# A change to a kernel

A Trainium2 kernel in raw Bass. Each change is traced through the code before it is run; then its result is given, and at the end why.

## The inputs

From the reference program:

~~~python
kernel_name = 'mk_adaln_ffn_d4_seqx_r8_ef7d70'
~~~

The reference program's inputs, by name, type and shape:

~~~text
x: float32 [4, 256, 256]
fside_BxSxS_0: float32 [4, 256, 256]
cond_512: float32 [4, 64]
L0_cond_w: float32 [256]
L0_cond_u: float32 [256]
L0_ffn_router_w: float32 [16, 256]
L0_ffn_w_gate: float32 [16, 256, 176]
L0_ffn_w_up: float32 [16, 256, 176]
L0_ffn_w_down: float32 [16, 176, 256]
L0_ffn_sh_gate: float32 [256, 704]
L0_ffn_sh_up: float32 [256, 704]
L0_ffn_sh_down: float32 [704, 256]
L0_ffn_sh_gate_w: float32 [256, 1]
L1_cond_w: float32 [256]
L1_cond_u: float32 [256]
L1_ffn_W_gate: float32 [16, 256]
L1_ffn_W_qkv: float32 [768, 256]
L2_cond_w: float32 [256]
L2_cond_u: float32 [256]
L2_ffn_weight: bfloat16 [256, 256]
L2_ffn_bias: bfloat16 [256]
L3_cond_w: float32 [256]
L3_cond_u: float32 [256]
L3_ffn_wg: float32 [256, 8]
L3_ffn_w1: float32 [8, 128, 256]
L3_ffn_w2: float32 [8, 256, 128]
~~~

## The kernel

This version passes the check below. Parts that the changes do not touch are left out, as marked.

~~~python
from contextlib import ExitStack
import numpy as np
import concourse.bass as bass
from concourse import mybir
from concourse.alu_op_type import AluOpType as ALU
F32 = mybir.dt.float32
F32R = mybir.dt.float32r
BF16 = mybir.dt.bfloat16
FP8 = mybir.dt.float8e4
ACT = mybir.ActivationFunctionType
AX = mybir.AxisListType
P = 128
LAYERS = 4
B, T, C, TE = 4, 256, 256, 64
N = B * T
CH = C // P
COLS = CH * N
HB = CH * B
PAIR = 2 * T
PAIRS = HB // 2
PAIR_ORDER = (0, 2, 1, 3)
Q4 = 512
TILES = N // P
E0, I_MOE, I_SH, K0 = 16, 176, 704, 4
GATES = E0 + 1
ROWS0 = E0 * I_MOE + I_SH
CHUNKS = -(-ROWS0 // (2 * P)) * 2
WCOLS = 2 * CH * P + C
RAWCOLS = WCOLS + P
HEADS, HD = 16, 16
E3, H3, K3 = 8, 128, 4
LEAD3 = 4
HID3 = 3
ACT3 = LEAD3 + 2
REP = 4
HROWS = REP * HD
VGAP = 3 * HD
VW = 3 * VGAP + 2 * HD
GROUPS = 6
PCOLS = GROUPS * Q4
BLOCKS = 2 * B
CAP = 30.0
LOW = -3.0e38
def at_least(eng, sem, value):
    if isinstance(value, int) and value <= 0:
        return
    eng.wait_ge(sem, value)
def build(nc, a, out):
    ctx = ExitStack()
    with ctx:
        def sb(name, shape, dt=F32):
            return ctx.enter_context(nc.sbuf_tensor(name, shape, dt))
        def sem(name):
            return ctx.enter_context(nc.semaphore(name))
        bank = [ctx.enter_context(nc.psum_tensor(f"bank{i}", [P, Q4], F32)) for i in range(8)]
# ... lines 56 to 75 left out
        EP = E0 + 8
# ... lines 77 to 85 left out
        ident = sb("ident", [P, P])
# ... lines 87 to 106 left out
        def sb0(name, shape, dt=F32):
            return own0.enter_context(nc.sbuf_tensor(name, shape, dt))
# ... lines 109 to 126 left out
        def sb1(name, shape, dt=F32):
            return own1.enter_context(nc.sbuf_tensor(name, shape, dt))
# ... lines 129 to 138 left out
        nmx = sb1("nmx", [P, 2, 2, 2, HEADS // 2], F32R)
        nmx_t = sb1("nmx_t", [2 * HEADS, 2, P])
# ... lines 141 to 145 left out
        def sb2(name, shape, dt=F32):
            return own2.enter_context(nc.sbuf_tensor(name, shape, dt))
# ... lines 148 to 155 left out
        act3 = sb2("act3", [P, ACT3, Q4])
        hid3 = sb2("hid3", [P, HID3, Q4])
        hid3_hi = sb2("hid3_hi", [P, HID3, Q4], F32R)
        hid3_lo = sb2("hid3_lo", [P, HID3, Q4], F32R)
# ... lines 160 to 174 left out
        v_zero = sem("v_zero")
# ... lines 176 to 224 left out
        c_kv = sem("c_kv")
# ... lines 226 to 230 left out
        t_kt = sem("t_kt")
        c_kt = sem("c_kt")
        t_a = sem("t_a")
        v_nmax = sem("v_nmax")
        v_nmx = sem("v_nmx")
        t_nmx = sem("t_nmx")
        c_nmx = sem("c_nmx")
        d_nmx = [sem("d_nmx0"), sem("d_nmx1")]
# ... lines 239 to 255 left out
        t_cb3 = sem("t_cb3")
        c_act3 = sem("c_act3")
        v_h3 = sem("v_h3")
        c_h3 = sem("c_h3")
        v_h3lo = sem("v_h3lo")
        t_d3 = sem("t_d3")
        block = ctx.enter_context(nc.Block())
        HALF_IT = CHUNKS // 2
        def seq(buf, col, n=T):
            return buf[:, bass.ds(col, n)] if not isinstance(col, int) else buf[:, col:col + n]
        def mixed(l, col, n):
            return mix[:, bass.ds(l * COLS + col, n)]
        def forward(v, l, p, st, den, j):
            src, fw, done = (ek, df, v_dscan) if den else (ekv, nf, v_nscan)
            d = decay_c[:, bass.ds(l * HB + p * 2 + j, 1)].to_broadcast([P, T])
            v.tensor_tensor_scan(out=fw[:, st, j * T:(j + 1) * T], data0=d, data1=src[:, p * PAIR + j * T:p * PAIR + (j + 1) * T],
                                 initial=0.0, op0=ALU.mult, op1=ALU.add).then_inc(done, 1)
        def backward(v, l, p, st, den, j):
            src, bw, done = (ek, db, v_dscan) if den else (ekv, nb, v_nscan)
            d = decay_c[:, bass.ds(l * HB + p * 2 + j, 1)].to_broadcast([P, T - 1])
            data = src[:, p * PAIR + j * T:p * PAIR + (j + 1) * T]
            rev = slice((j + 1) * T - 2, j * T - 1 if j else None, -1)
            v.tensor_tensor_scan(out=bw[:, st, rev], data0=data[:, T - 1:0:-1], data1=d,
                                 initial=0.0, op0=ALU.add, op1=ALU.mult).then_inc(done, 1)
        def scans(v, l, p, st, den):
            for j in range(2):
                forward(v, l, p, st, den, j)
                backward(v, l, p, st, den, j)
        def guard_den(v, st, part):
            cut = slice(part * T, (part + 1) * T)
            v.tensor_scalar(out=df[:, st, cut], in0=df[:, st, cut], scalar1=1e-8, scalar2=None,
                            op0=ALU.max).then_inc(v_guard, 1)
        def invert_den(v, st, part, quarter, k):
            cut = slice(part * T + quarter * P, part * T + (quarter + 1) * P)
            v.wait_ge(v_guard, 2 * k + part + 1)
            v.reciprocal(df[:, st, cut], df[:, st, cut]).then_inc(v_den, 1)
        def finish_mix(v, l, p, st, num):
            for j in range(2):
                cut = slice(j * T, (j + 1) * T)
                v.scalar_tensor_tensor(out=mixed(l, p * PAIR + j * T, T), in0=num[:, cut],
                                       scalar=tmul_c[:, p * 2 + j:p * 2 + j + 1], in1=df[:, st, cut],
                                       op0=ALU.mult, op1=ALU.mult).then_inc(v_mix, 1)
        def pool_dkv(g, l, p, st):
            g.tensor_tensor(out=dkv[:, st, :], in0=mixed(l, p * PAIR, PAIR), in1=f[:, p * PAIR:(p + 1) * PAIR],
                            op=ALU.mult).then_inc(p_dkv, 1)
        def pool_sums(g, l, p, st, k):
            g.wait_ge(v_dscan, 4 * (k + 1))
            g.tensor_tensor(out=df[:, st, :], in0=df[:, st, :], in1=db[:, st, :], op=ALU.add).then_inc(p_dsum, 1)
            g.wait_ge(c_ek, 2)
            g.wait_ge(p_dsum, k + 1)
            g.tensor_tensor(out=df[:, st, :], in0=df[:, st, :], in1=mixed(l, p * PAIR, PAIR), op=ALU.add).then_inc(p_den, 1)
            g.wait_ge(v_nscan, 4 * (k + 1))
            g.tensor_tensor(out=nf[:, st, :], in0=nf[:, st, :], in1=nb[:, st, :], op=ALU.add).then_inc(p_nsum, 1)
            g.wait_ge(p_nsum, k - PAIRS + 1)
            g.tensor_tensor(out=nf[:, st, :], in0=nf[:, st, :], in1=dkv[:, st, :], op=ALU.add).then_inc(p_num, 1)
        def chunk(i):
            return slice(PAIR_ORDER[i] * Q4, (PAIR_ORDER[i] + 1) * Q4)
        def of_batch(buf, b, layer=0):
            return buf[:, layer * COLS:(layer + 1) * COLS].rearrange("p (h n) -> p h n", h=CH)[:, :, b * T:(b + 1) * T]
        def halves(buf):
            return buf.rearrange("p (h n) -> p h n", h=CH)
        def sigmoid_of(c, l, i):
            c.wait_ge(v_x, (i + 1) if l == 1 else 4 + TILES + i + 1)
            c.wait_ge(s_ready, 4 * l + i - 1)
            c.activation(sig[:, i % 2, :], x[:, chunk(i)], ACT.Sigmoid).then_inc(c_sig, 1)
        def high_of(c, l, i):
            c.wait_ge(s_ready, 4 * l + i + 1)
            c.activation(s_hi[:, chunk(i)], s[:, chunk(i)], ACT.Copy).then_inc(c_shi, 1)
        R0 = 33
        R3 = R0 + 9
        ALIST = [[(r, m, nm) for m in range(0, 8, nm) for r in range(2)] for nm in (4, 2)]
        BLIST = [(kc, r, m, nm) for kc, nm in ((0, 2), (1, 4)) for m in range(0, 4, nm) for r in range(2)]
        AHEAD = 3
        ASTEPS = [[[0], [1], [2], [3], [], []], [[0, 1], [2, 3], [4], [5], [6], [7]]]
        EARLY = {5: [(0, gi) for gi in range(4)], 6: [(1, gi) for gi in range(4)], 7: [(1, gi) for gi in range(4, 8)]}
        def a_before(t):
            return sum(len(ALIST[i % 2]) for i in range(t))
        def p_at(buf, k, kc, r, m, nm):
            w = T if kc == 0 else P
            at = (0 if kc == 0 else 8 * T) + (r * 4 + m) * w
            return buf[k % 2][:, at:at + nm * w]
        COND_STEPS = {1: (("add", 0), ("add", 1), ("product", 0), ("product", 1), ("add", 2), ("low", 0),
                          ("add", 3), ("low", 1), ("product", 2), ("product", 3), ("low", 2), ("low", 3)),
                      3: (("add", 0), ("add", 1), ("product", 0), ("product", 1), ("add", 2), ("add", 3),
                          ("product", 2), ("product", 3), ("low", 0), ("low", 1), ("low", 2), ("low", 3))}
        def cond_dve(v, l, add):
            for step, i in COND_STEPS[l]:
                if step == "add":
                    add(i)
                elif step == "product":
                    v.wait_ge(c_sig, 4 * l + i + 1)
                    v.wait_ge(v_mix, 8 * l + 8)
                    if l == 3:
                        v.wait_ge(v_xq, 4)
                    v.tensor_tensor(out=s[:, chunk(i)], in0=sig[:, i % 2, :],
                                    in1=mix[:, l * COLS + chunk(i).start:l * COLS + chunk(i).stop], op=ALU.mult).then_inc(s_ready, 1)
                else:
                    v.wait_ge(c_shi, (4 if l == 1 else 8) + i + 1)
                    v.tensor_tensor(out=s_lo[:, chunk(i)], in0=s[:, chunk(i)], in1=s_hi[:, chunk(i)].bitcast(F32),
                                    op=ALU.subtract).then_inc(v_slo, 1)
        @block.sync
        def _(sp):
# ... lines 358 to 379 left out
            for t in range(TILES):
                sp.wait_ge(c_nmx, t + 1)
                for r in range(2):
                    at = r * HROWS + (REP - 1) * HD
                    sp.dma_start(qs[at:at + 2, :, t * P:(t + 1) * P].bitcast(F32),
                                 nmx_t[r * HEADS:(r + 1) * HEADS, t % 2, :]).then_inc(d_nmx[t % 2], 16)
            for i, q in enumerate(PAIR_ORDER):
                sp.wait_ge(v_x, 4 + TILES + 4 + i + 1)
# ... lines 388 to 391 left out
        def _(c):
# ... lines 393 to 407 left out
            for k, p in enumerate(PAIR_ORDER):
                cut = slice(p * PAIR, (p + 1) * PAIR)
                c.wait_ge(s_ready, k + 1)
                c.activation(s_hi[:, cut], s[:, cut], ACT.Copy).then_inc(c_shi, 1)
            c.wait_ge(d_raw[0], 16)
            c.activation(whi[0][:, :], raw[:, 0, :], ACT.Copy).then_inc(c_whi, 1)
            def exp_euk(l):
                c.wait_ge(v_cap, 2 * CH + 2 * l)
                c.activation(mixed(l, 0, COLS), mixed(l, 0, COLS), ACT.Exp).then_inc(c_euk, 1)
# ... lines 417 to 423 left out
            def body(i, first, last):
                for n in range(4):
                    ch, hf = n // 2, n % 2
                    if last and n == 1:
                        c.wait_ge(d_w1, 32)
                        c.activation(wq_hi[:, :, :], w1raw[:, :, 0:C], ACT.Copy).then_inc(c_w1, 1)
                        c.activation(wkv_hi[:, :, :], w1raw[:, :, C:3 * C], ACT.Copy).then_inc(c_w1, 1)
                    c.wait_ge(t_g, 4 * i + n + 1)
                    at_least(c, v_up, 4 * i + n - 1)
                    c.activation(sil[:, hf, :], bank[4][:, :], ACT.Silu).then_inc(c_sil, 1)
                    if first and n == 0:
                        for j in range(2):
                            c.wait_ge(t_rtr, j + 1)
                            c.activation(gate_t[:, j * Q4:(j + 1) * Q4], bank[7 - j][0:2 * GATES, :], ACT.Copy).then_inc(c_gate, 1)
                    if hf == 0 and not (last and ch == 1):
                        at_least(c, t_down, 4 * i + 2 * ch)
                        c.wait_ge(d_raw[1 - ch], 16 * (i + 1 + ch))
                        c.activation(whi[1 - ch][:, :], raw[:, 1 - ch, :], ACT.Copy).then_inc(c_whi, 1)
                    c.wait_ge(v_hid, 4 * i + n + 1)
                    at_least(c, t_down, 4 * i + n - 1)
                    c.activation(hid_hi[:, hf, :], hid[:, hf, :], ACT.Copy).then_inc(c_hhi, 1)
            body(0, True, False)
            with c.Fori(1, HALF_IT - 1) as i:
                body(i, False, False)
            body(HALF_IT - 1, False, True)
            for i in range(5):
                if i < 4:
                    sigmoid_of(c, 1, i)
                if i >= 1:
                    high_of(c, 1, i - 1)
            for n in range(4):
                if n == 2:
                    c.wait_ge(v_r, R0 + 2)
                    c.activation(prob[:, :, 0:HEADS], prob[:, :, 0:HEADS], ACT.Exp).then_inc(c_r, 1)
                c.wait_ge(t_qc, n + 1)
                c.activation(qc_hi[:, n % 2, (n // 2) * Q4:(n // 2 + 1) * Q4], bank[5 + n % 2][:, :], ACT.Copy).then_inc(c_qc, 1)
            def key_copy(t):
                c.wait_ge(t_kt, t + 1)
                c.activation(keys_t[:, t * P:(t + 1) * P], bank[6 + t % 2][:, 0:P], ACT.Copy).then_inc(c_kt, 1)
            for t in range(TILES + 3):
                if t < TILES:
                    c.wait_ge(t_kv, t + 1)
                    at_least(c, v_red, t - 1)
                    c.activation(kvs[:, t % 2, :], bank[t % 2][:, :], ACT.Copy).then_inc(c_kv, 1)
                if 1 <= t <= TILES:
                    u = t - 1
                    for j in range(2):
                        c.wait_ge(t_qs, 2 * u + j + 1)
                        c.activation(qs[:, u % 4 * 2 + j, (u // 4) * Q4:(u // 4 + 1) * Q4], bank[2 + j][:, :], ACT.Copy).then_inc(c_qs, 1)
                if t >= 3:
                    key_copy(t - 3)
            def maxima(t):
                c.wait_ge(t_nmx, t + 1)
                at_least(c, d_nmx[t % 2], 32 * (t // 2))
                c.activation(nmx_t[:, t % 2, :], bank[6][0:2 * HEADS, 0:P], ACT.Copy).then_inc(c_nmx, 1)
            for t in range(AHEAD):
                maxima(t)
            for k in range(BLOCKS):
                for gi in range(GROUPS):
                    g = k * GROUPS + gi
                    c.wait_ge(t_b, g + 1)
                    kc, r, m, nm = BLIST[gi]
                    at_least(c, t_pv, k - 1)
                    c.activation(p_at(pexp, k, kc, r, m, nm), bank[2 + g % 2][:, :], ACT.Exp, scale=HD ** -0.5).then_inc(c_p, 1)
                    if gi == 1 and k >= 1 and k + AHEAD - 1 < TILES:
                        maxima(k + AHEAD - 1)
            for b in range(B):
                c.wait_ge(v_x, 4 + 2 * b + 2)
                c.wait_ge(s_ready, 8 + b - 1)
                c.activation(halves(sig[:, b % 2, :]), of_batch(x, b), ACT.Sigmoid).then_inc(c_sig, 1)
            c.wait_ge(d_w3, 32)
            c.activation(w3a_hi[:, :, :], w3a_raw, ACT.Copy).then_inc(c_w3, 1)
            c.activation(w3b_hi[:, :, :], w3b_raw, ACT.Copy).then_inc(c_w3, 1)
            def layer2_out(i):
                c.wait_ge(t_l2, i + 1)
                at_least(c, v_y2b, i - 1)
                c.activation(y2a[:, i % 2, :], bank[PAIR_ORDER[i]][:, :], ACT.Copy, scale=scale2[:, 0:1]).then_inc(c_y2, 1)
            layer2_out(0)
            layer2_out(1)
            for i in range(4):
                sigmoid_of(c, 3, i)
                if i < 2:
                    layer2_out(i + 2)
# ... lines 507 to 510 left out
            def hidden3(n):
                c.wait_ge(t_h3, n + 1)
                at_least(c, v_h3, n - ACT3 + 1)
                c.activation(act3[:, n % ACT3, :], bank[4 + n % 2][:, :], ACT.Relu).then_inc(c_act3, 1)
            c.wait_ge(v_r, R3 + 3)
            c.activation(prob[:, :, 0:E3], prob[:, :, 0:E3], ACT.Exp).then_inc(c_r, 1)
            for n in range(LEAD3 - 1):
                hidden3(n)
            for j in range(2):
                c.wait_ge(t_rtr, 2 + j + 1)
                c.activation(gate3_t[:, j * Q4:(j + 1) * Q4], bank[7 - j][0:2 * E3, :], ACT.Copy).then_inc(c_gate, 1)
            hidden3(LEAD3 - 1)
            for n in range(2 * E3):
                if n + LEAD3 < 2 * E3:
                    hidden3(n + LEAD3)
                c.wait_ge(v_h3, n + 1)
                at_least(c, t_d3, n - HID3 + 1)
                c.activation(hid3_hi[:, n % HID3, :], hid3[:, n % HID3, :], ACT.Copy).then_inc(c_h3, 1)
        @block.vector
        def _(v):
            v.wait_ge(d_small, 48)
            v.tensor_reduce(out=tsum[:, :], in_=temb[:, :, :], op=ALU.add, axis=AX.X).then_inc(v_tf, 1)
            v.memset(db[:, :, T - 1::T], 0.0).then_inc(v_zero, 1)
            v.memset(nb[:, :, T - 1::T], 0.0).then_inc(v_zero, 1)
            def cap(h):
                cut = slice(h * N, (h + 1) * N)
                v.wait_ge(d_f[h], 16)
                v.tensor_scalar(out=ek[:, cut], in0=f[:, cut], scalar1=CAP, scalar2=None, op0=ALU.min).then_inc(v_cap, 1)
                v.tensor_scalar(out=mix[:, cut], in0=f[:, cut], scalar1=ucol[:, 0, h:h + 1], scalar2=CAP,
                                op0=ALU.add, op1=ALU.min).then_inc(v_cap, 1)
            cap(0)
            v.wait_ge(c_tf, 1)
            v.tensor_scalar(out=tdecay[:, :], in0=tf[:, :], scalar1=0.5, scalar2=0.5, op0=ALU.mult, op1=ALU.add).then_inc(v_tf, 1)
            for h in range(CH):
                v.tensor_scalar(out=tmul[:, h, :], in0=tf[:, :], scalar1=0.2, scalar2=0.8, op0=ALU.mult, op1=ALU.add).then_inc(v_tf, 1)
            v.wait_ge(c_tf, 3)
            v.wait_ge(v_tf, 4)
            for b in range(B):
                v.tensor_scalar(out=decay[:, :, :, b], in0=wdec[:, :, :], scalar1=tdecay[:, b:b + 1], scalar2=None,
                                op0=ALU.mult).then_inc(v_tf, 1)
            v.wait_ge(v_tf, 8)
            def product(k):
                cut = chunk(k)
                v.wait_ge(v_mix, 2 * k + 2)
                v.wait_ge(c_sig, k + 1)
                v.tensor_tensor(out=s[:, cut], in0=s[:, cut], in1=mix[:, cut], op=ALU.mult).then_inc(s_ready, 1)
            for k in range(PAIRS + 1):
                st = (k - 1) % 2
# ... lines 559 to 589 left out
            v.tensor_tensor(out=s_lo[:, COLS - PAIR:COLS], in0=s[:, COLS - PAIR:COLS], in1=s_hi[:, COLS - PAIR:COLS].bitcast(F32),
                            op=ALU.subtract).then_inc(v_slo, 1)
            v.wait_ge(t_rout, 1)
            lg = bank[7][:, :].rearrange("p (t e) -> p t e", t=TILES)[:, :, 0:E0]
            v.tensor_reduce(out=rmax[:, :], in_=lg, op=ALU.max, axis=AX.X).then_inc(v_r, 1)
            v.wait_ge(v_r, 1)
            v.tensor_tensor(out=prob[:, :, 0:E0], in0=lg, in1=rmax[:, :].unsqueeze(2).to_broadcast([P, TILES, E0]),
                            op=ALU.subtract).then_inc(v_r, 1)
            v.memset(prob[:, :, E0:EP], -1.0).then_inc(v_r, 1)
            v.wait_ge(c_r, 1)
# ... lines 600 to 603 left out
            v.tensor_tensor(out=prob[:, :, 0:E0], in0=prob[:, :, 0:E0],
                            in1=rsum[:, :].unsqueeze(2).to_broadcast([P, TILES, E0]), op=ALU.mult).then_inc(v_r, 1)
            v.wait_ge(v_r, 6)
            W = E0 + 8 - K0
# ... lines 608 to 620 left out
            v.reciprocal(rsum[:, :], rsum[:, :]).then_inc(v_r, 1)
            v.tensor_tensor(out=prob[:, :, 0:E0], in0=prob[:, :, 0:E0], in1=repl[:, :, 0:E0], op=ALU.mult).then_inc(v_r, 1)
            v.wait_ge(c_r, 2)
            v.tensor_scalar(out=rsg[:, :], in0=rsg[:, :], scalar1=1.0, scalar2=None, op0=ALU.add).then_inc(v_r, 1)
            v.wait_ge(v_r, 29)
            v.tensor_tensor(out=gates[:, :, 0:E0], in0=prob[:, :, 0:E0],
                            in1=rsum[:, :].unsqueeze(2).to_broadcast([P, TILES, E0]), op=ALU.mult).then_inc(v_r, 1)
            v.reciprocal(gates[:, :, E0], rsg[:, :]).then_inc(v_r, 1)
            v.wait_ge(v_r, 31)
            v.tensor_copy(gsplit[:, :, 0, :], gates[:, :, :]).then_inc(v_r, 1)
            v.wait_ge(v_r, 32)
            v.tensor_tensor(out=gsplit[:, :, 1, :], in0=gates[:, :, :], in1=gsplit[:, :, 0, :].bitcast(F32),
                            op=ALU.subtract).then_inc(v_r, 1)
            def body(i, wkv):
                l, p, k = wkv if wkv else (0, 0, 0)
                st = p % 2
                for n in range(4):
                    ch, hf = n // 2, n % 2
                    v.wait_ge(t_u, 4 * i + n + 1)
                    v.wait_ge(c_sil, 4 * i + n + 1)
                    v.tensor_tensor(out=up[:, :], in0=bank[5][:, :], in1=sil[:, hf, :], op=ALU.mult).then_inc(v_up, 1)
                    if wkv and n < 2:
                        forward(v, l, p, st, n == 0, 0)
# ... lines 644 to 648 left out
                    v.wait_ge(v_up, 4 * i + n + 1)
                    v.tensor_tensor(out=hid[:, hf, :], in0=bank[6][:, :], in1=up[:, :], op=ALU.mult).then_inc(v_hid, 1)
                    if wkv and n < 2:
                        backward(v, l, p, st, n == 0, 0)
# ... lines 653 to 673 left out
            def add_experts(i):
                v.wait_ge(t_down, 4 * HALF_IT - (1 if i < 2 else 0))
                v.tensor_tensor(out=x[:, chunk(i)], in0=bank[PAIR_ORDER[i]][:, :], in1=x[:, chunk(i)], op=ALU.add).then_inc(v_x, 1)
            cond_dve(v, 1, add_experts)
            def queries_low(n):
                cut = slice((n // 2) * Q4, (n // 2 + 1) * Q4)
                v.wait_ge(c_qc, n + 1)
                v.tensor_tensor(out=qc_lo[:, n % 2, cut], in0=bank[5 + n % 2][:, :], in1=qc_hi[:, n % 2, cut].bitcast(F32),
                                op=ALU.subtract).then_inc(v_qc, 1)
# ... lines 683 to 714 left out
            def maxima_of(t, gi):
                r, m, nm = ALIST[t % 2][gi]
                v.wait_ge(t_a, a_before(t) + gi + 1)
                v.tensor_reduce(out=nmax[:, t % 2, r, m:m + nm], in_=bank[4 + r][:, :].rearrange("p (m k) -> p m k", m=nm),
                                op=ALU.max, axis=AX.X, negate=True).then_inc(v_nmax, 1)
            def maxima_parts(t):
                v.wait_ge(v_nmax, a_before(t + 1))
                at_least(v, t_nmx, t - 1)
                v.tensor_copy(nmx[:, t % 2, :, 0, :], nmax[:, t % 2, :, :]).then_inc(v_nmx, 1)
                v.wait_ge(v_nmx, 2 * t + 1)
                v.tensor_tensor(out=nmx[:, t % 2, :, 1, :], in0=nmax[:, t % 2, :, :], in1=nmx[:, t % 2, :, 0, :].bitcast(F32),
                                op=ALU.subtract).then_inc(v_nmx, 1)
            for t in range(TILES):
# ... lines 728 to 742 left out
                v.tensor_tensor(out=kst[:, u, :, 1, :], in0=kv1[:, u, 0, :].unsqueeze(1).to_broadcast([P, 2, HD]),
                                in1=kst[:, u, :, 0, :].bitcast(F32), op=ALU.subtract).then_inc(v_kst, 1)
            def block_end(k, step):
                acc = bank[k % 2]
# ... lines 747 to 752 left out
                else:
                    v.wait_ge(v_rden, 2 * k + j + 1)
                    v.tensor_tensor(out=yt[j * P // 2:(j + 1) * P // 2, k % 2, :], in0=acc[0:P // 2, cols],
                                    in1=rden[:, cols], op=ALU.mult).then_inc(v_y, 1)
                if step == 3:
                    cut = slice((k % 2) * N + (k // 2) * T, (k % 2) * N + (k // 2 + 1) * T)
                    v.wait_ge(v_y, 2 * k + 2)
                    v.tensor_tensor(out=x[:, cut], in0=yt[:, k % 2, :], in1=x[:, cut], op=ALU.add).then_inc(v_x, 1)
            def peak_of(b):
                v.wait_ge(c_sig, 8 + b + 1)
                v.wait_ge(v_mix, 24)
                if b == B - 1:
                    v.tensor_tensor(out=of_batch(s, b), in0=halves(sig[:, b % 2, :]), in1=of_batch(mix, b, 2), op=ALU.mult).then_inc(s_ready, 1)
                v.wait_ge(s_ready, 8 + b + 1)
                v.tensor_reduce(out=peak[:, CH * b:CH * (b + 1)], in_=of_batch(s, b), op=ALU.max, axis=AX.X,
                                apply_absolute_value=True).then_inc(v_peak, 1)
# ... lines 769 to 783 left out
            v.tensor_scalar(out=w2q[:, :, :], in0=w2in[:, :, :], scalar1=peakinv[:, 1:2], scalar2=None,
                            op0=ALU.mult, saturate=False).then_inc(v_wq2, 1)
            for k in range(BLOCKS + 2):
                for gi in range(GROUPS):
# ... lines 788 to 804 left out
            v.reciprocal(peakinv[:, 0:1], peakall[:, 0:1]).then_inc(v_peak, 1)
            v.tensor_tensor(out=scale2[:, :], in0=peakall[:, 0:1], in1=peakall[:, 1:2], op=ALU.mult).then_inc(v_peak, 1)
            v.wait_ge(v_peak, 8)
            for i in range(4):
                v.tensor_scalar(out=xq[:, chunk(i)], in0=s[:, chunk(i)], scalar1=peakinv[:, 0:1], scalar2=None,
                                op0=ALU.mult, saturate=False).then_inc(v_xq, 1)
            def add_layer2(i):
                v.wait_ge(c_y2, i + 1)
                v.tensor_scalar(out=y2b[:, i % 2, :], in0=y2a[:, i % 2, :], scalar1=b2[:, PAIR_ORDER[i] // 2:PAIR_ORDER[i] // 2 + 1],
                                scalar2=None, op0=ALU.add).then_inc(v_y2b, 1)
                v.wait_ge(v_y2b, i + 1)
                v.tensor_tensor(out=x[:, chunk(i)], in0=x[:, chunk(i)], in1=y2b[:, i % 2, :], op=ALU.add).then_inc(v_x, 1)
# ... lines 817 to 834 left out
            v.tensor_tensor(out=prob[:, :, 0:E3], in0=prob[:, :, 0:E3],
                            in1=rmax[:, :].unsqueeze(2).to_broadcast([P, TILES, E3]), op=ALU.subtract).then_inc(v_r, 1)
            v.wait_ge(c_r, 4)
            v.tensor_tensor(out=prob[:, :, 0:E3], in0=prob[:, :, 0:E3], in1=repl[:, :, 0:E3], op=ALU.mult).then_inc(v_r, 1)
            v.wait_ge(v_r, R3 + 4)
            v.tensor_reduce(out=rsum[:, :], in_=prob[:, :, 0:E3], op=ALU.add, axis=AX.X).then_inc(v_r, 1)
            v.wait_ge(v_r, R3 + 5)
            v.reciprocal(rsum[:, :], rsum[:, :]).then_inc(v_r, 1)
            v.wait_ge(v_r, R3 + 6)
            v.tensor_tensor(out=prob[:, :, 0:E3], in0=prob[:, :, 0:E3],
                            in1=rsum[:, :].unsqueeze(2).to_broadcast([P, TILES, E3]), op=ALU.mult).then_inc(v_r, 1)
            v.wait_ge(v_r, R3 + 7)
            v.tensor_scalar(out=gates[:, :, 0:E3], in0=prob[:, :, 0:E3], scalar1=1.0, scalar2=None, op0=ALU.add).then_inc(v_r, 1)
            v.wait_ge(v_r, R3 + 8)
            v.tensor_tensor(out=gates[:, :, 0:E3], in0=gates[:, :, 0:E3], in1=prob[:, :, 0:E3], op=ALU.subtract).then_inc(v_r, 1)
            v.wait_ge(v_r, R3 + 9)
            v.tensor_tensor(out=gates[:, :, 0:E3], in0=gates[:, :, 0:E3], in1=repl[:, :, 0:E3], op=ALU.mult).then_inc(v_r, 1)
            v.wait_ge(v_r, R3 + 10)
            v.tensor_copy(gsplit3[:, :, 0, :], gates[:, :, 0:E3]).then_inc(v_r, 1)
            v.wait_ge(v_r, R3 + 11)
            v.tensor_tensor(out=gsplit3[:, :, 1, :], in0=gates[:, :, 0:E3], in1=gsplit3[:, :, 0, :].bitcast(F32),
                            op=ALU.subtract).then_inc(v_r, 1)
            for n in range(2 * E3):
                v.wait_ge(c_act3, n + 1)
                v.wait_ge(t_cb3, n + 1)
                v.tensor_tensor(out=hid3[:, n % HID3, :], in0=bank[6 + n % 2][:, :], in1=act3[:, n % ACT3, :], op=ALU.mult).then_inc(v_h3, 1)
                v.wait_ge(c_h3, n + 1)
                at_least(v, t_d3, n - HID3 + 1)
                v.tensor_tensor(out=hid3_lo[:, n % HID3, :], in0=hid3[:, n % HID3, :], in1=hid3_hi[:, n % HID3, :].bitcast(F32),
                                op=ALU.subtract).then_inc(v_h3lo, 1)
            for i in range(4):
                v.wait_ge(t_d3, 2 * E3 - (1 if i < 2 else 0))
                v.tensor_tensor(out=x[:, chunk(i)], in0=bank[PAIR_ORDER[i]][:, :], in1=x[:, chunk(i)], op=ALU.add).then_inc(v_x, 1)
        @block.gpsimd
        def _(g):
            g.memset(ident[:, :], 0.0).then_inc(p_id, 1)
            g.wait_ge(p_id, 1)
            g.affine_select(out=ident[:, :], in_=ident[:, :], compare_op=ALU.not_equal, fill=1.0, base=0,
                            pattern=[[-1, P]], channel_multiplier=1).then_inc(p_id, 1)
            for k, p in enumerate(PAIR_ORDER):
                cut = slice(p * PAIR, (p + 1) * PAIR)
                g.wait_ge(c_ek, p // 2 + 1)
                g.tensor_tensor(out=ekv[:, cut], in0=ek[:, cut], in1=f[:, cut], op=ALU.mult).then_inc(p_ekv, 1)
                g.wait_ge(c_euk, p // 2 + 1)
                at_least(g, t_num, k - 1)
                pool_dkv(g, 0, p, k % 2)
                g.wait_ge(v_dscan, 4 * (k + 1))
                g.tensor_tensor(out=df[:, k % 2, :], in0=df[:, k % 2, :], in1=db[:, k % 2, :], op=ALU.add).then_inc(p_dsum, 1)
                g.wait_ge(p_dsum, k + 1)
                g.tensor_tensor(out=df[:, k % 2, :], in0=df[:, k % 2, :], in1=mix[:, cut], op=ALU.add).then_inc(p_den, 1)
            for k, p in enumerate(PAIR_ORDER[:-1]):
                cut = slice(p * PAIR, (p + 1) * PAIR)
                g.wait_ge(c_shi, k + 1)
                g.tensor_tensor(out=s_lo[:, cut], in0=s[:, cut], in1=s_hi[:, cut].bitcast(F32), op=ALU.subtract).then_inc(p_slo, 1)
            g.dma_start(spread[:, :, :, :], a["spread"]).then_inc(d_spread, 16)
            def split(c, slot, done, loads):
                g.wait_ge(d_raw[slot], 16 * loads)
                g.wait_ge(c_whi, c + 1)
                at_least(g, t_down, done)
                g.tensor_tensor(out=wlo[slot][:, :], in0=raw[:, slot, 0:WCOLS], in1=whi[slot][:, 0:WCOLS].bitcast(F32),
                                op=ALU.subtract).then_inc(p_wlo, 1)
            split(0, 0, 0, 1)
            def body(i, wkv, last=False):
# ... lines 898 to 902 left out
                if last:
                    g.wait_ge(c_w1, 1)
                    g.tensor_tensor(out=wq_lo[:, :, :], in0=w1raw[:, :, 0:C], in1=wq_hi[:, :, :].bitcast(F32),
                                    op=ALU.subtract).then_inc(p_w1, 1)
                    g.wait_ge(c_w1, 2)
                    g.tensor_tensor(out=wkv_lo[:, :, :], in0=w1raw[:, :, C:3 * C], in1=wkv_hi[:, :, :].bitcast(F32),
                                    op=ALU.subtract).then_inc(p_w1, 1)
                if wkv:
                    pool_sums(g, l, p, p % 2, k)
# ... lines 912 to 920 left out
            g.wait_ge(v_x, 4)
            g.tensor_copy(identb[:, :], ident[:, :]).then_inc(p_const, 1)
            g.memset(negmask[:, :], 0.0).then_inc(p_id, 1)
            g.wait_ge(p_id, 3)
# ... lines 925 to 932 left out
            for t in range(TILES):
                g.wait_ge(c_kv, t + 1)
                if t == 0:
                    g.wait_ge(v_k1, TILES + 1)
                kv4 = kvs[:, t % 2, :].rearrange("p (a h d) -> p a h d", a=2, h=HEADS)
                g.tensor_tensor(out=kv4, in0=kv4,
                                in1=repl[:, t, 0:HEADS].unsqueeze(1).unsqueeze(3).to_broadcast([P, 2, HEADS, HD]),
                                op=ALU.mult).then_inc(p_kv, 1)
            g.wait_ge(v_wpeak, CH + 1)
            g.partition_all_reduce(peakall[:, 1:2], peak2[:, 1:2], channels=P, reduce_op=bass.bass_isa.ReduceOp.max).then_inc(p_peak, 1)
            for i in range(BLOCKS * GROUPS):
# ... lines 944 to 946 left out
                g.affine_select(out=d, in_=d, compare_op=ALU.is_ge, fill=0.0, base=0,
                                pattern=[[0, 2 if kc == 0 else 4], [1, P]], channel_multiplier=-1).then_inc(p_sel, 1)
            for b in range(B - 1):
                g.wait_ge(c_sig, 8 + b + 1)
                g.wait_ge(v_mix, 24)
                g.tensor_tensor(out=of_batch(s, b), in0=halves(sig[:, b % 2, :]), in1=of_batch(mix, b, 2), op=ALU.mult).then_inc(s_ready, 1)
            g.wait_ge(v_peak, 5)
            g.partition_all_reduce(peakall[:, 0:1], peak2[:, 0:1], channels=P, reduce_op=bass.bass_isa.ReduceOp.max).then_inc(p_peak, 1)
            g.dma_start(sel3[:, :, :], a["sel3"]).then_inc(d_sel3, 16)
            g.wait_ge(c_w3, 1)
            g.tensor_tensor(out=w3a_lo[:, :, :], in0=w3a_raw, in1=w3a_hi[:, :, :].bitcast(F32), op=ALU.subtract).then_inc(p_w3, 1)
            g.wait_ge(c_w3, 2)
            g.tensor_tensor(out=w3b_lo[:, :, :], in0=w3b_raw, in1=w3b_hi[:, :, :].bitcast(F32), op=ALU.subtract).then_inc(p_w3, 1)
        @block.tensor
        def _(t):
# ... lines 962 to 964 left out
            for k in range(PAIRS + 1):
                if k < PAIRS:
# ... lines 967 to 970 left out
                    mm(bank[k % 2][:, :], ident[:, :], nf[:, k % 2, :], start=False, stop=False)
                    mm(bank[k % 2][:, :], ident[:, :], nb[:, k % 2, :], start=False, stop=True).then_inc(t_num, 1)
                if k in (PAIRS - 1, PAIRS):
                    t.wait_ge(s_ready, 2 if k < PAIRS else 4)
                    t.wait_ge(d_in, 32)
                    for i in range(4 * (k - PAIRS + 1), 4 * (k - PAIRS + 2)):
# ... lines 977 to 982 left out
            def down(slot, hf, n_done, first, last):
                t.wait_ge(c_hhi, n_done)
                t.wait_ge(v_hlo, n_done)
                for ch in range(CH):
                    cols = slice(2 * CH * P + ch * P, 2 * CH * P + (ch + 1) * P)
                    o = bank[2 * ch + hf][:, :]
                    mm(o, whi[slot][:, cols], hid_hi[:, hf, :], start=first, stop=False)
                    mm(o, whi[slot][:, cols], hid_lo[:, hf, :], start=False, stop=False)
                    m = mm(o, wlo[slot][:, cols], hid_hi[:, hf, :], start=False, stop=last)
                m.then_inc(t_down, 1)
# ... lines 993 to 1026 left out
            def keep_warm(bk, count):
                for _ in range(count):
                    mm(bank[bk][:, :], ident[:, :], w1raw[:, 0, 0:Q4], start=True, stop=True)
            def router(bk, w, width, n_s, j):
                t.wait_ge(s_ready, n_s - 2 * (1 - j))
                r = bank[bk][:, :].rearrange("p (t e) -> p t e", t=TILES)
                for i in range(4 * j, 4 * j + 4):
                    for k in range(CH):
                        m = mm(r[:, i, 0:width], s[:, k * N + i * P:k * N + (i + 1) * P], w[:, k, :],
                               start=(k == 0), stop=(k == CH - 1))
                if j == 1:
                    m.then_inc(t_rout, 1)
            def key_rows(i):
                t.wait_ge(v_kst, 2 * i + 2)
                at_least(t, c_kt, i - 1)
                nc.tensor.transpose(bank[6 + i % 2][:, 0:P], kst[:, i % 2, :, :, :].rearrange("p r a d -> p (r a d)").bitcast(F32),
                                    ident[:, :]).then_inc(t_kt, 1)
            t.wait_ge(d_w1, 32)
            keep_warm(7, 2)
# ... lines 1046 to 1055 left out
                    r = slice(k * N + (n // 2) * Q4, k * N + (n // 2 + 1) * Q4)
                    mm(bank[5 + n % 2][:, :], wq_hi[:, k, w], s_hi[:, r], start=(k == 0), stop=False)
                    mm(bank[5 + n % 2][:, :], wq_hi[:, k, w], s_lo[:, r], start=False, stop=False)
                    last = mm(bank[5 + n % 2][:, :], wq_lo[:, k, w], s_hi[:, r], start=False, stop=(k == CH - 1))
                last.then_inc(t_qc, 1)
            t.wait_ge(d_spread, 16)
            def scores_for_maxima(i, gi):
                r, m0, nm = ALIST[i % 2][gi]
                kw = P * (i % 2 + 1)
                bk = bank[4 + r][:, :].rearrange("p (m k) -> p m k", m=nm)
                at_least(t, v_nmax, a_before(i) + gi - 1)
                mm(bk[:, :, kw - P:kw], identb[:, :], negmask[:, :].unsqueeze(1).to_broadcast([P, nm, P]),
                   start=True, stop=False, skip_group_check=True)
                rows = slice(r * HROWS, (r + 1) * HROWS)
                for m in range(m0, m0 + nm):
                    last = mm(bk[:, m - m0, :], qs[rows, m, i * P:(i + 1) * P], keys_t[rows, (i // 2) * T:(i // 2) * T + kw],
                              start=False, stop=(m == m0 + nm - 1), skip_group_check=True)
                last.then_inc(t_a, 1)
            for i in range(TILES + 2):
                if i < TILES:
                    at_least(t, c_kv, i - 1)
                    for k in range(CH):
                        r = slice(k * N + i * P, k * N + (i + 1) * P)
                        mm(bank[i % 2][:, :], s_hi[:, r], wkv_hi[:, k, :], start=(k == 0), stop=False)
                        mm(bank[i % 2][:, :], s_lo[:, r], wkv_hi[:, k, :], start=False, stop=False)
                        last = mm(bank[i % 2][:, :], s_hi[:, r], wkv_lo[:, k, :], start=False, stop=(k == CH - 1))
                    last.then_inc(t_kv, 1)
                if i == 1:
                    t.wait_ge(v_qc, 4)
                if 1 <= i <= TILES:
                    for j in range(2):
                        m = (i - 1) % 4 * 2 + j
                        cols = slice(((i - 1) // 4) * Q4, ((i - 1) // 4 + 1) * Q4)
                        at_least(t, c_qs, 2 * (i - 2) + j + 1 if i >= 2 else 0)
                        mm(bank[2 + j][:, :], spread[:, 0, m % 4, :], qc_hi[:, m // 4, cols], start=True, stop=False)
                        mm(bank[2 + j][:, :], spread[:, 1, m % 4, :], qc_lo[:, m // 4, cols], start=False, stop=True).then_inc(t_qs, 1)
                if i >= 2:
                    key_rows(i - 2)
                if i in EARLY:
                    if i == min(EARLY):
                        t.wait_ge(c_qs, 8)
                        t.wait_ge(c_kt, 2)
                        t.wait_ge(p_const, 2)
                    for tile, gi in EARLY[i]:
                        scores_for_maxima(tile, gi)
            t.wait_ge(c_kt, TILES)
            t.wait_ge(c_qs, 2 * TILES)
            t.wait_ge(p_const, 2)
            def maxima_rows(i):
                t.wait_ge(v_nmx, 2 * i + 2)
                at_least(t, c_nmx, i)
                nc.tensor.transpose(bank[6][0:2 * HEADS, 0:P], nmx[:, i % 2, :, :, :].rearrange("p r a m -> p (r a m)").bitcast(F32),
                                    ident[:, :]).then_inc(t_nmx, 1)
            def scores(g):
                k = g // GROUPS
                kc, r, m, nm = BLIST[g % GROUPS]
                m0 = (k % 2) * 4 + m
                at = (k // 2) * T
                rows = slice(r * HROWS, (r + 1) * HROWS)
                at_least(t, c_p, g - 1)
                mm(bank[2 + g % 2][:, :].rearrange("p (m q) -> p m q", m=nm), keys_t[rows, at + kc * P:at + (kc + 1) * P],
                   qs[rows, m0:m0 + nm, at + kc * P:at + T], start=True, stop=True).then_inc(t_b, 1)
            def times_values(k, part):
                jobs = [(0, 0), (1, 0), (1, 1), (1, 2), (1, 3), (0, 1), (0, 2), (0, 3)]
                if part == 0:
                    t.wait_ge(p_sel, GROUPS * (k + 1))
                    t.wait_ge(v_val, 2 * (k // 2) + 2)
                    t.wait_ge(p_const, 4)
                    at_least(t, v_y, 2 * (k - 1))
                for n in range(part * len(jobs) // 5, (part + 1) * len(jobs) // 5):
                    kc, j = jobs[n]
                    w = T - kc * P
                    weights = p_at(pexp, k, kc, j % 2, 0, 4).rearrange("p (g m q) -> p g m q", g=2, m=2)[:, :, j // 2, :]
                    values = vals[:, 2 * (k // 2) + kc, VGAP - j * HD:VGAP - j * HD + P]
                    last = mm(bank[k % 2][:, :].rearrange("p (g q) -> p g q", g=2)[:, :, T - w:T], values, weights,
                              start=(n == 0), stop=(n == len(jobs) - 1), skip_group_check=True)
                if part == 4:
                    last.then_inc(t_pv, 1)
            maxima_rows(0)
            maxima_rows(1)
            for gi in range(len(ALIST[0])):
                scores_for_maxima(AHEAD - 1, gi)
            maxima_rows(AHEAD - 1)
            for k in range(BLOCKS + 1):
                if k % 2 == 0 and k < BLOCKS:
                    t.wait_ge(d_nmx[0], 32 * (k // 2 + 1))
                    t.wait_ge(d_nmx[1], 32 * (k // 2 + 1))
                for gi in range(GROUPS):
                    if k < BLOCKS:
                        scores(k * GROUPS + gi)
                    if k + AHEAD < TILES:
                        for ai in ASTEPS[(k + AHEAD) % 2][gi]:
                            scores_for_maxima(k + AHEAD, ai)
                    if gi == 1 and k >= 1 and k + AHEAD - 1 < TILES:
                        maxima_rows(k + AHEAD - 1)
                    if gi >= 1 and 1 <= k <= BLOCKS:
                        times_values(k - 1, gi - 1)
            t.wait_ge(v_wq2, 2)
            for i, q in enumerate(PAIR_ORDER):
                t.wait_ge(v_xq, 2 if i < 2 else 4)
                for k in range(CH):
                    last = mm(bank[q][:, :], w2q[:, k, (q // 2) * P:(q // 2 + 1) * P],
                              xq[:, k * N + (q % 2) * Q4:k * N + (q % 2 + 1) * Q4], start=(k == 0), stop=(k == CH - 1))
                last.then_inc(t_l2, 1)
            for j in range(2):
                router(7, wg3, E3, 16, j)
            def hidden3(n):
                e, hf = n // 2, n % 2
                at_least(t, c_act3, n - 1)
                for k in range(CH):
                    w = slice(e * H3, (e + 1) * H3)
                    r = slice(k * N + hf * Q4, k * N + (hf + 1) * Q4)
                    mm(bank[4 + hf][:, :], w3a_hi[:, k, w], s_hi[:, r], start=(k == 0), stop=False)
                    mm(bank[4 + hf][:, :], w3a_hi[:, k, w], s_lo[:, r], start=False, stop=False)
                    m = mm(bank[4 + hf][:, :], w3a_lo[:, k, w], s_hi[:, r], start=False, stop=(k == CH - 1))
                m.then_inc(t_h3, 1)
# ... lines 1172 to 1185 left out
            def down3(n):
                t.wait_ge(c_h3, n + 1)
                t.wait_ge(v_h3lo, n + 1)
                e, hf = n // 2, n % 2
                for ch in range(CH):
                    cols = slice(ch * P, (ch + 1) * P)
                    o = bank[2 * ch + hf][:, :]
                    mm(o, w3b_hi[:, e, cols], hid3_hi[:, n % HID3, :], start=(e == 0), stop=False)
                    mm(o, w3b_hi[:, e, cols], hid3_lo[:, n % HID3, :], start=False, stop=False)
                    m = mm(o, w3b_lo[:, e, cols], hid3_hi[:, n % HID3, :], start=False, stop=(e == E3 - 1))
                m.then_inc(t_d3, 1)
            for n in range(2 * E3):
                e, hf = n // 2, n % 2
                if n + LEAD3 < 2 * E3:
                    hidden3(n + LEAD3)
                at_least(t, v_h3, n - 1)
                mm(bank[6 + hf][:, :], sel3[:, e, :], gate3_t[:, hf * Q4:(hf + 1) * Q4], start=True, stop=True).then_inc(t_cb3, 1)
                if n >= 2:
                    down3(n - 2)
            down3(2 * E3 - 2)
            down3(2 * E3 - 1)
OUT_SHAPE = (B, T, C)
def lay_out(np_, inputs):
# ... lines 1209 to 1214 left out
    def rows(e, sh):
        w = np_.zeros((C, CHUNKS * P), np_.float32)
        w[:, :E0 * I_MOE] = e.transpose(1, 0, 2).reshape(C, E0 * I_MOE)
        w[:, E0 * I_MOE:ROWS0] = sh
        return w.reshape(CH, P, CHUNKS, P)
# ... lines 1220 to 1247 left out
    a["sel3"] = np_.ascontiguousarray(np_.tile(np_.repeat(np_.eye(E3, dtype=np_.float32)[:, :, None], P, axis=2), (2, 1, 1)))
    return a
def kernel(**inputs):
    import numpy as _np
    import concourse.bacc as _bacc
    from concourse.bass_utils import run_bass_kernel_spmd as _run
    nc = _bacc.Bacc("TRN2", target_bir_lowering=False, num_devices=1)
    arrays = lay_out(_np, inputs)
    aps = {k: nc.dram_tensor("in_" + k, v.shape, mybir.dt.from_np(v.dtype), kind="ExternalInput").ap() for k, v in arrays.items()}
    res = nc.dram_tensor("res", (C, N), F32, kind="ExternalOutput").ap()
    build(nc, aps, res)
    r = _run(nc, [{"in_" + k: v for k, v in arrays.items()}], core_ids=[0])
    return _np.ascontiguousarray(r.results[0]["res"].T).reshape(OUT_SHAPE)
~~~

## The check

Each version is built for the chip and then run in the instruction-level simulator with its race detector on. The run must end, and the outputs must be finite and agree with the reference within bounds. A version can fail by a data race, a semaphore race, a deadlock, NaN or inf, wrong values, a read of memory that it has not written, or a refusal by the build. The simulator fills memory that was never written with NaN and refuses most reads of bytes that still belong to an earlier tile.

## Change 1, to the kernel above

~~~diff
--- before.py
+++ after.py
@@ -327,7 +327,8 @@
         BLIST = [(kc, r, m, nm) for kc, nm in ((0, 2), (1, 4)) for m in range(0, 4, nm) for r in range(2)]
         AHEAD = 3
         ASTEPS = [[[0], [1], [2], [3], [], []], [[0, 1], [2, 3], [4], [5], [6], [7]]]
-        EARLY = {5: [(0, gi) for gi in range(4)], 6: [(1, gi) for gi in range(4)], 7: [(1, gi) for gi in range(4, 8)]}
+        EARLY = {5: [(0, gi) for gi in range(4)], 6: [(1, gi) for gi in range(4)], 7: [(1, gi) for gi in range(4, 8)],
+                 8: [(2, gi) for gi in range(2)]}
         def a_before(t):
             return sum(len(ALIST[i % 2]) for i in range(t))
         def p_at(buf, k, kc, r, m, nm):
@@ -460,6 +461,10 @@
             def key_copy(t):
                 c.wait_ge(t_kt, t + 1)
                 c.activation(keys_t[:, t * P:(t + 1) * P], bank[6 + t % 2][:, 0:P], ACT.Copy).then_inc(c_kt, 1)
+            def maxima(t):
+                c.wait_ge(t_nmx, t + 1)
+                at_least(c, d_nmx[t % 2], 32 * (t // 2))
+                c.activation(nmx_t[:, t % 2, :], bank[6][0:2 * HEADS, 2 * P:3 * P], ACT.Copy).then_inc(c_nmx, 1)
             for t in range(TILES + 3):
                 if t < TILES:
                     c.wait_ge(t_kv, t + 1)
@@ -472,12 +477,8 @@
                         c.activation(qs[:, u % 4 * 2 + j, (u // 4) * Q4:(u // 4 + 1) * Q4], bank[2 + j][:, :], ACT.Copy).then_inc(c_qs, 1)
                 if t >= 3:
                     key_copy(t - 3)
-            def maxima(t):
-                c.wait_ge(t_nmx, t + 1)
-                at_least(c, d_nmx[t % 2], 32 * (t // 2))
-                c.activation(nmx_t[:, t % 2, :], bank[6][0:2 * HEADS, 0:P], ACT.Copy).then_inc(c_nmx, 1)
-            for t in range(AHEAD):
-                maxima(t)
+                if t in (8, 9):
+                    maxima(t - 8)
             for k in range(BLOCKS):
                 for gi in range(GROUPS):
                     g = k * GROUPS + gi
@@ -485,7 +486,7 @@
                     kc, r, m, nm = BLIST[gi]
                     at_least(c, t_pv, k - 1)
                     c.activation(p_at(pexp, k, kc, r, m, nm), bank[2 + g % 2][:, :], ACT.Exp, scale=HD ** -0.5).then_inc(c_p, 1)
-                    if gi == 1 and k >= 1 and k + AHEAD - 1 < TILES:
+                    if gi == 1 and k + AHEAD - 1 < TILES:
                         maxima(k + AHEAD - 1)
             for b in range(B):
                 c.wait_ge(v_x, 4 + 2 * b + 2)
@@ -532,6 +533,7 @@
             v.tensor_reduce(out=tsum[:, :], in_=temb[:, :, :], op=ALU.add, axis=AX.X).then_inc(v_tf, 1)
             v.memset(db[:, :, T - 1::T], 0.0).then_inc(v_zero, 1)
             v.memset(nb[:, :, T - 1::T], 0.0).then_inc(v_zero, 1)
+            v.wait_ge(v_zero, 2)
             def cap(h):
                 cut = slice(h * N, (h + 1) * N)
                 v.wait_ge(d_f[h], 16)
@@ -854,14 +856,18 @@
             v.wait_ge(v_r, R3 + 11)
             v.tensor_tensor(out=gsplit3[:, :, 1, :], in0=gates[:, :, 0:E3], in1=gsplit3[:, :, 0, :].bitcast(F32),
                             op=ALU.subtract).then_inc(v_r, 1)
-            for n in range(2 * E3):
-                v.wait_ge(c_act3, n + 1)
-                v.wait_ge(t_cb3, n + 1)
-                v.tensor_tensor(out=hid3[:, n % HID3, :], in0=bank[6 + n % 2][:, :], in1=act3[:, n % ACT3, :], op=ALU.mult).then_inc(v_h3, 1)
-                v.wait_ge(c_h3, n + 1)
-                at_least(v, t_d3, n - HID3 + 1)
-                v.tensor_tensor(out=hid3_lo[:, n % HID3, :], in0=hid3[:, n % HID3, :], in1=hid3_hi[:, n % HID3, :].bitcast(F32),
-                                op=ALU.subtract).then_inc(v_h3lo, 1)
+            for n in range(2 * E3 + 1):
+                if n < 2 * E3:
+                    v.wait_ge(c_act3, n + 1)
+                    v.wait_ge(t_cb3, n + 1)
+                    at_least(v, v_h3lo, n - HID3 + 1)
+                    v.tensor_tensor(out=hid3[:, n % HID3, :], in0=bank[6 + n % 2][:, :], in1=act3[:, n % ACT3, :], op=ALU.mult).then_inc(v_h3, 1)
+                if n >= 1:
+                    m = (n - 1) % HID3
+                    v.wait_ge(c_h3, n)
+                    at_least(v, t_d3, n - HID3)
+                    v.tensor_tensor(out=hid3_lo[:, m, :], in0=hid3[:, m, :], in1=hid3_hi[:, m, :].bitcast(F32),
+                                    op=ALU.subtract).then_inc(v_h3lo, 1)
             for i in range(4):
                 v.wait_ge(t_d3, 2 * E3 - (1 if i < 2 else 0))
                 v.tensor_tensor(out=x[:, chunk(i)], in0=bank[PAIR_ORDER[i]][:, :], in1=x[:, chunk(i)], op=ALU.add).then_inc(v_x, 1)
@@ -1071,6 +1077,11 @@
                     last = mm(bk[:, m - m0, :], qs[rows, m, i * P:(i + 1) * P], keys_t[rows, (i // 2) * T:(i // 2) * T + kw],
                               start=False, stop=(m == m0 + nm - 1), skip_group_check=True)
                 last.then_inc(t_a, 1)
+            def maxima_rows(i):
+                t.wait_ge(v_nmx, 2 * i + 2)
+                at_least(t, c_nmx, i)
+                nc.tensor.transpose(bank[6][0:2 * HEADS, 2 * P:3 * P], nmx[:, i % 2, :, :, :].rearrange("p r a m -> p (r a m)").bitcast(F32),
+                                    ident[:, :]).then_inc(t_nmx, 1)
             for i in range(TILES + 2):
                 if i < TILES:
                     at_least(t, c_kv, i - 1)
@@ -1098,14 +1109,11 @@
                         t.wait_ge(p_const, 2)
                     for tile, gi in EARLY[i]:
                         scores_for_maxima(tile, gi)
+                if i in (7, 8):
+                    maxima_rows(i - 7)
             t.wait_ge(c_kt, TILES)
             t.wait_ge(c_qs, 2 * TILES)
             t.wait_ge(p_const, 2)
-            def maxima_rows(i):
-                t.wait_ge(v_nmx, 2 * i + 2)
-                at_least(t, c_nmx, i)
-                nc.tensor.transpose(bank[6][0:2 * HEADS, 0:P], nmx[:, i % 2, :, :, :].rearrange("p r a m -> p (r a m)").bitcast(F32),
-                                    ident[:, :]).then_inc(t_nmx, 1)
             def scores(g):
                 k = g // GROUPS
                 kc, r, m, nm = BLIST[g % GROUPS]
@@ -1131,11 +1139,8 @@
                               start=(n == 0), stop=(n == len(jobs) - 1), skip_group_check=True)
                 if part == 4:
                     last.then_inc(t_pv, 1)
-            maxima_rows(0)
-            maxima_rows(1)
-            for gi in range(len(ALIST[0])):
+            for gi in range(2, len(ALIST[0])):
                 scores_for_maxima(AHEAD - 1, gi)
-            maxima_rows(AHEAD - 1)
             for k in range(BLOCKS + 1):
                 if k % 2 == 0 and k < BLOCKS:
                     t.wait_ge(d_nmx[0], 32 * (k // 2 + 1))
@@ -1146,7 +1151,7 @@
                     if k + AHEAD < TILES:
                         for ai in ASTEPS[(k + AHEAD) % 2][gi]:
                             scores_for_maxima(k + AHEAD, ai)
-                    if gi == 1 and k >= 1 and k + AHEAD - 1 < TILES:
+                    if gi == 1 and k + AHEAD - 1 < TILES:
                         maxima_rows(k + AHEAD - 1)
                     if gi >= 1 and 1 <= k <= BLOCKS:
                         times_values(k - 1, gi - 1)
~~~

### Trace

1. The diff, in order:
   - EARLY gains key 8: tile 2, groups 0 and 1 (banks 4 and 5, `t_a`).
   - ACT `maxima` moves above the tile loop, reads `bank[6][0:32, 2P:3P]`, and runs at t = 8, 9.
   - The ACT block loop runs `maxima(2)` at k = 0, gi = 1.
   - DVE gains `v.wait_ge(v_zero, 2)`.
   - The DVE expert loop is skewed by one trip (`hid3`, `hid3_lo`, `v_h3`, `v_h3lo`).
   - PE `maxima_rows` moves up, writes `bank[6][0:32, 2P:3P]`, and runs at i = 7, 8. Its three calls before the block loop go, and the tile 2 scores start at gi = 2.
   - The PE block loop runs `maxima_rows(2)` at k = 0, gi = 1.

2. `v.wait_ge(v_zero, 2)`: the two memsets directly before it on DVE raise `v_zero` to 2. It closes.

3. Does the skewed loop overwrite `hid3` too early? At n = 3, slot 0 is written after `at_least(v, v_h3lo, 1)`, so low part 0 is complete. The ACT read of slot 0 is covered by `v.wait_ge(c_h3, 1)`, passed at trip 1. At n = 15, `v_h3lo >= 13` covers low part 12, and the c_h3 wait of 14 passed at trip 14. At n = 16 only low part 15 runs, waiting `c_h3 >= 16` and `t_d3 >= 13`, which releases slot 0 of `hid3_lo` from product 12. Both operands of the subtraction were written.

4. Can the skew deadlock? PE at n = 2 issues cb3(2), which needs `v_h3 >= 1`, then `down3(0)`, which needs `v_h3lo >= 1`. DVE gives low part 0 at trip 1, after `hid3` 1, whose cb3(1) was issued earlier. At PE n = 3, cb3(3) needs `v_h3 >= 2`, and `down3(1)` needs low part 1, given at trip 2 after cb3(2). In general low part n-2 comes at trip n-1, needing cb3(n-1), already issued. ACT `hidden3(n + 4)` needs `v_h3 >= n - 1`, which DVE has passed. The final output adds wait for `t_d3` of 15 or 16. No cycle.

5. Do the early scores of tile 2 have their inputs? `kw` is P for i = 2, and the keys are columns T to T+P, which is key tile 2. Before them on PE, `key_rows(6)` waits `c_kt >= 5`. The queries lie in half 0, covered by `c_qs >= 8` at i = 5. For gi = 0, `a_before(2)` = 12, so the wait is `v_nmax >= 11`, which guards bank 4 against the reduction two groups back. PE later resumes with gi = 2, so the `t_a` order is kept.

6. Can the DMA into `qs` for tiles 0 and 1 collide with the remaining `qs` copies? Tile 0 and 1 columns are 0 to 255, and ACT copies u = 4 to 7 write columns 512 to 1023. Tile 0 and 1 scores have completed, because `v_nmx` follows their reductions. The accesses are disjoint.

7. Counts of the moved maxima: ACT does tiles 0 and 1 in the tile loop, 2 at k = 0, and 3 to 7 at k = 1 to 5. PE has the same order. `maxima(2)` waits `d_nmx[0] >= 32`, so slot 0 is free and the 32 increments of tile 0 cannot be mistaken for those of tile 2. PE at k = 0 waits both `d_nmx` at 32, supplied by tiles 0 and 1. Counts match.

8. Does PE block DVE by waiting at i = 7? `maxima_rows(0)` needs `v_nmx >= 2`. All four groups of tile 0 went out at i = 5, and every kv product by i = 7. Where DVE runs `maxima_parts` is in the lines left out after `for t in range(TILES):`, so this place cannot be decided fully. Nothing printed makes a cycle.

9. Bank 6 now has two users inside the tile loop. `key_rows` writes `bank[6 + i % 2][:, 0:P]`, so key tiles 4 and 6 use bank 6, and `key_copy` reads them on ACT. The maxima use columns 256 to 383 of that bank, partitions 0 to 31. The bytes are disjoint, but the Trainium skill (PSUM) states that TensorE writing and ScalarE reading one bank and quadrant collide even at disjoint columns, and that the guard must be by bank and quadrant. Is each pair ordered?

10. First pair: `maxima(0)` on ACT against `key_rows(6)` on PE. PE after `maxima_rows(0)` goes to i = 8: the spread products wait `c_qs >= 13` and 14 (ACT t = 7), then `key_rows(6)` waits `v_kst >= 14` and `c_kt >= 5` (`key_copy(4)`, also t = 7). ACT at t = 8 does the two `qs` copies of u = 7, then `key_copy(5)`, then `maxima(0)`. PE waits `c_nmx >= 1` only in `maxima_rows(1)`, after `key_rows(6)`. In the reverse direction, `maxima(0)` waits only `t_nmx >= 1`, and `key_copy(5)` waits `t_kt >= 6`, short of the 7 that `key_rows(6)` gives. Neither direction is ordered. The `key_rows` transpose covers all 128 partitions, so quadrant 0 is shared.

11. Second pair: `key_copy(6)` on ACT at t = 9 reads bank 6 columns 0:P. `maxima_rows(1)` on PE at i = 8 writes bank 6 after `v_nmx >= 4` and `c_nmx >= 1`. The latter is met by ACT at t = 8, before `key_copy(6)`. `v_nmx` depends on the tile 1 reductions, and those scores need only early keys. No printed wait reaches `c_kt >= 7`. This pair is open too.

12. The removed placement explains the gap: the old `maxima_rows(0)` stood after `t.wait_ge(c_kt, TILES)`, so every `key_copy` had ended and no `key_rows` remained. The lines at i = 7 and 8 now run before that wait. Column separation prevents stale values but not the bank conflict. `maxima_rows(2)` at k = 0 still lies behind the wait and is clean.

13. Weighing: the expert loop, counts and inputs close. The faults are the unordered same-bank pairs of steps 10 and 11, with the first met at i = 8. The forecast is a PSUM bank conflict reported as a data race. The doubt is whether the detector counts disjoint columns of one bank; a deadlock through the omitted DVE order is a lesser possibility.

Verdict before the run: it fails with a data race (chance of passing: 30 in 100).

### Result

The version failed with a data race.

~~~text
PsumBankConflict: PSUM bank conflict (core 0): PE WRITE(bank6) and the earlier Activation READ(bank6) both use PSUM bank 6, partitions 0-31, and nothing orders them: the earlier instruction is Activation instruction #204 and engine PE is only synchronized with Activation instructions through #200.
Prior Instruction I-376 : ACT Activation wait:S[t_kt]>=5 out=[dt.float32r@keys_t_set+512:[[1024, 128], [1, 128]]] in=[dt.float32@bank6_set:[[512, 128], [1, 128]], 0, 1, 0] func=ActivationFunctionType.Copy  update:S[c_kt]++1
Current Instruction I-2931 :  PE Matmult wait:S[v_nmx]>=2 out=[dt.float32@bank6_set+256:[[512, 32], [1, 128]]] in=[dt.float32@ident_set:[[128, 128], [1, 128]], dt.float32@nmx_set:[[64, 128], [1, 32]]] start_tensor_calc=True stop_tensor_calc=True is_transpose=True tile_size=(128, 32) tile_position=(0, 0)  update:S[t_nmx]++1
~~~

## Trying a fix

Steps 9 to 11 found the same kind of fault in two other pairs. The message names a third: PE `maxima_rows(0)` (`v_nmx >= 2`, bank 6 from column 256) against the earlier ACT `key_copy(4)` (`t_kt >= 5`, `keys_t` from 512), partitions 0-31. The new call at i = 7 follows `key_rows(5)`, whose wait is only `c_kt >= 4`, while `key_copy(4)` raises it to 5. With the early maxima kept in bank 6, a repair must order every bank 6 neighbour, here with `c_kt >= 5` before `maxima_rows(0)`, `c_nmx >= 1` before `key_rows(6)`, `c_kt >= 7` before `maxima_rows(1)`. Waits at the calls keep the early placement. Moving the maxima to bank 7 would meet `key_rows(5)` and `key_rows(7)` instead, and separate columns do not help.

~~~diff
--- before.py
+++ after.py
@@ -1102,4 +1102,6 @@
                         mm(bank[2 + j][:, :], spread[:, 1, m % 4, :], qc_lo[:, m // 4, cols], start=False, stop=True).then_inc(t_qs, 1)
                 if i >= 2:
+                    if i == TILES:
+                        t.wait_ge(c_nmx, 1)
                     key_rows(i - 2)
                 if i in EARLY:
@@ -1111,4 +1113,5 @@
                         scores_for_maxima(tile, gi)
                 if i in (7, 8):
+                    t.wait_ge(c_kt, 5 if i == 7 else 7)
                     maxima_rows(i - 7)
             t.wait_ge(c_kt, TILES)
~~~

All three ACT and PE pairs on bank 6 become ordered. The new risk is a cycle. `key_copy(4)` needs only PE work issued by i = 7; `maxima(0)` needs the spread products of u = 7, `key_rows(5)` and `maxima_rows(0)`, all earlier on PE; `key_copy(6)` needs `key_rows(6)`, also earlier. The later `maxima_rows(2)` waits `c_nmx >= 2`. What remains is the left-out DVE order behind `v_nmx >= 4` at i = 8, so a pass is likely. Chance of passing: 86 in 100.

The patched version passed the check.

The run bears out the three waits together: no conflict and no deadlock, so the left-out DVE order that the forecast guessed at holds. No hunk was tested alone, and the patched version was not run on a chip. The patch cures the fault; `key_rows(6)` now waits for `maxima(0)`. In bank 7 the maxima would not meet `key_rows(5)`, which precedes them on PE, but `key_copy(5)`. `key_copy(4)` does not need PE work alone: it also sits behind `v_red >= 6`, which left-out DVE lines raise.

## Why change 1 failed

The rule is by PSUM bank and 32-partition quadrant, as the Trainium skill's PSUM page states: PE writing and ACT reading one bank and quadrant need an order even at disjoint columns. On a chip, overlapping accesses raise an error and may corrupt the read, so the fault can do harm there; this was not run on a chip.

Before the change, `t.wait_ge(c_kt, TILES)` stood before every `maxima_rows`.

The trace in hindsight. Steps 9 and 12 decided it: bank 6 is shared between key rows and maxima, and the calls were moved ahead of `t.wait_ge(c_kt, TILES)`. The reported pair was missed.

Step 13 is false: "the first met at i = 8". The fault comes at i = 7.

The pairs of steps 10 and 11 rest on the printed waits alone and were not reported, and the DVE lines behind `v_kst` and `v_nmx` are partly left out; the patched version orders both, and no run tested them separately. Step 8 rested on left-out DVE lines; the passing run shows no deadlock there.

The result settles the doubt over disjoint columns: this checker counts the bank and partitions 0-31.

To carry over. When a PSUM write is moved ahead of a wait and placed in spare columns of a bank still in use, check its order against every other engine's access to that bank and quadrant, starting with the reads issued just before it.
